# A change to a kernel

A Trainium2 kernel in raw Bass. Each change is traced through the code before it is run; then its result is given, and at the end why.

## The inputs

The reference program's inputs, by name, type and shape:

~~~text
x: float32 [2048, 256]
adj: float32 [2048, 2048]
L0_gnn_Wq: float32 [256, 2048]
L0_gnn_Wk: float32 [256, 2048]
L0_gnn_Wv: float32 [256, 2048]
L0_gnn_Wout: float32 [2048, 256]
L1_gnn_W1: float32 [256, 64]
L1_gnn_W2: float32 [64, 64]
L1_gnn_W3: float32 [256, 64]
L1_gnn_U1: float32 [2, 256, 256]
L1_gnn_U2: float32 [2, 256, 256]
L1_gnn_U3: float32 [2, 256, 256]
L1_gnn_gamma: float32 [256]
L1_gnn_beta: float32 [256]
L2_gnn_W: float32 [256, 256]
L2_gnn_b: float32 [256]
L3_gnn_weight: float32 [256, 256]
~~~

## The kernel

This version passes the check below. Parts that the changes do not touch are left out, as marked.

~~~python
from contextlib import ExitStack
import concourse.bass as bass
from concourse import mybir
F32 = mybir.dt.float32
F16 = mybir.dt.float16
BF16 = mybir.dt.bfloat16
I32 = mybir.dt.int32
U32 = mybir.dt.uint32
ALU = mybir.AluOpType
ACT = mybir.ActivationFunctionType
X = mybir.AxisListType.X
ABSMAX = bass.bass_isa.ReduceOp.absmax
ds = bass.ds
P = 128
N, D, HEADS = 2048, 256, 8
T = N // P
KC = D // P
CH = N // (N // HEADS)
ROWS = N // HEADS
BANK = 512
# ... lines 21 to 23 left out
P_SCALE = 32768.0
VW_SCALE = 2.0 ** -7
LN_EPS = 1e-5
LO_GAIN = 2048.0
DEG_SCALE = 0.25
A_SCALE = 64.0
X_SCALE = 1024.0
# ... lines 31 to 38 left out
class Chain:
    def __init__(self, engine, sem, base=0):
        self.engine, self.sem, self.base, self.n = engine, sem, base, 0
# ... lines 42 to 44 left out
    def wait(self):
        self.engine.wait_ge(self.sem, self.base + self.n)
    def note(self, ins):
        self.n += 1
        ins.then_inc(self.sem, 1)
# ... lines 50 to 62 left out
def build(nc, a, out):
    g = ExitStack()
    def sb(stack, name, shape, dt=F32):
        return stack.enter_context(nc.sbuf_tensor(name, shape, dt))
    def ps(stack, name, shape, dt=F32):
        return stack.enter_context(nc.psum_tensor(name, shape, dt))
    with g:
        def phase(run, *args, **kwargs):
            own = []
            def sem(name):
                own.append(nc.alloc_semaphore(name))
                return own[-1]
            run(nc, sb, ps, sem, *args, **kwargs)
            nc.clear_and_free_semaphores(own)
            nc.all_engine_barrier()
        bias_d = nc.dram_tensor("bias_scratch", (T, P, BW), F32, kind="Internal").ap()
        at_d = nc.dram_tensor("adjT_scratch", (T, P, 2 * N), F16, kind="Internal").ap()
        x_d = nc.dram_tensor("x_scratch", (P, T, D), F32, kind="Internal").ap()
        acc = sb(g, "acc", [P, T, D])
        ident = sb(g, "ident", [P, P])
        am = sb(g, "am", [P, 4])
        winv = sb(g, "winv", [P, 4])
        sc = sb(g, "sc", [P, 8])
        halfp = sb(g, "halfp", [P, T])
        deg = sb(g, "deg", [P, 2, T])
        with ExitStack() as c:
            WH = [sb(c, f"w{n}_hi", [P, KC, N], F16) for n in "qkv"]
            WL = [sb(c, f"w{n}_lo", [P, KC, N], F16) for n in "qkv"]
            hT_hi = sb(c, "hT_hi", [P, KC, N], F16)
            hT_lo = sb(c, "hT_lo", [P, KC, N], F16)
            phase(setup, a, bias_d, acc, ident, am, winv, sc, halfp, WH, WL, hT_hi, hT_lo)
            phase(adjacency, a["adj"], bias_d, at_d, sc, ident, deg)
            phase(attend, a["L0_gnn_Wout"], bias_d, acc, ident, winv, sc, WH, WL, hT_hi, hT_lo)
# ... lines 96 to 108 stand in the diff
                QT, KT = sb(c1, "logit_q", [P, N]), sb(c1, "logit_k", [P, N])
                for step in range(2):
                    X_ = (Y, XA)[step]
                    phase(refresh, f"qk{step}", acc if step == 0 else XA, X_, ident, halfp, norm=(step == 0),
                          logits=(w1, w2, w3, QT, KT), parts=Xp, rows=X_SCALE)
                    phase(nucleus, f"nuc{step}", QT, KT, Xp, XA, ident,
# ... lines 115 to 133 stand in the diff
    dve, pool = sem("setup_dve"), sem("setup_pool")
    extremes, largest, powers, w_hi, stats_done = sem("extremes"), sem("largest"), sem("powers"), sem("w_hi"), sem("stats_done")
    rstd_done, centred, rectified, h_tp, h_hi, h_lo = (sem(s) for s in ("rstd_done", "centred", "rectified", "h_tp", "h_hi", "h_lo"))
    ident_made = sem("ident_made")
    with ExitStack() as c:
        stage = [sb(c, f"w_stage{n}", [P, KC, N]) for n in range(3)]
        hx = sb(c, "hx", [P, T, D])
        stats, mv = sb(c, "stats", [P, T, 6]), sb(c, "mv", [P, T, 2])
        rstd = sb(c, "rstd", [P, T])
        ext = sb(c, "ext", [P, 8])
        wo = acc
        tp = [ps(c, f"h_tp{n}", [P, BANK]) for n in range(2)]
        block = nc.Block()
        with block:
            @block.sync
            def _(sp):
                sp.dma_start(hx[:, :, :], a["x"].rearrange("(t p) d -> p t d", p=P)).then_inc(x_loaded, 16)
                for n, w in enumerate(("Wq", "Wk", "Wv")):
                    sp.dma_start(stage[n][:, :, :], a["L0_gnn_" + w].rearrange("(k p) n -> p k n", p=P)).then_inc(w_loaded[n], 16)
                sp.dma_start(wo[:, :, :], a["L0_gnn_Wout"].rearrange("(t p) d -> p t d", p=P)).then_inc(w_loaded[3], 16)
                sp.wait_ge(extremes, 1)
                for q in range(2):
                    sp.dma_start(acc[:, :, :].rearrange("p (c q) d -> p c q d", q=2)[:, :, q, :],
                                 nodes(a["x"])[:, :, q, :]).then_inc(rest_loaded, 16)
                sp.wait_ge(rest_loaded, 32)
            @block.gpsimd
            def _(pl):
                nc.gpsimd.memset(ident[:, :], 0.0).then_inc(pool, 1)
                pl.wait_ge(pool, 1)
                nc.gpsimd.affine_select(out=ident[:, :], in_=ident[:, :], compare_op=ALU.not_equal, fill=1.0, base=0,
                                        pattern=[[-1, P]], channel_multiplier=1).then_inc(ident_made, 1)
                nc.gpsimd.memset(halfp[:, :], -0.5).then_inc(pool, 1)
                pl.wait_ge(stats_done, 1)
                nc.gpsimd.tensor_scalar(rstd[:, :], mv[:, :, 1], LN_EPS, None, ALU.add).then_inc(pool, 1)
                pl.wait_ge(pool, 3)
                nc.gpsimd.tensor_tensor(rstd[:, :], rstd[:, :], halfp[:, :], ALU.pow).then_inc(rstd_done, 1)
                pl.wait_ge(extremes, 1)
                nc.gpsimd.partition_all_reduce(am[:, :], ext[:, 0:4], P, ABSMAX).then_inc(largest, 1)
# ... lines 172 to 208 left out
            def _(s):
                for t in range(T):
                    s.wait_ge(centred, t + 1)
                    nc.scalar.activation(hx[:, t, :], hx[:, t, :], ACT.Relu, scale=H_SCALE).then_inc(rectified, 1)
                s.wait_ge(powers, 1)
                for n in range(3):
                    nc.scalar.activation(WH[n][:, :, :], stage[n][:, :, :], ACT.Copy, scale=winv[:, n:n + 1]).then_inc(w_hi, 1)
                for b in range(2 * T // 4):
                    k, t0 = b % KC, b // KC * BANK
                    s.wait_ge(h_tp, b + 1)
                    nc.scalar.activation(hT_hi[:, k, t0:t0 + BANK], tp[b % 2][:, :], ACT.Copy).then_inc(h_hi, 1)
            @block.tensor
            def _(pe):
                pe.wait_ge(ident_made, 1)
                pe.wait_ge(rectified, T)
                for b in range(2 * T // 4):
                    k, t0 = b % KC, b // KC * 4
                    if b >= 2:
                        pe.wait_ge(h_lo, b - 1)
                    for t in range(4):
                        last = nc.tensor.transpose(tp[b % 2][:, t * P:(t + 1) * P], hx[:, t0 + t, k * P:(k + 1) * P], ident[:, :])
                    last.then_inc(h_tp, 1)
def adjacency(nc, sb, ps, sem, adj, bias_d, at_d, sc, ident, deg):
    loaded = [sem(f"adj_loaded{q}") for q in range(2)]
    (doubled, zeroed, made, dve, tposed, hi_done, lo_done, summed) = (
        sem("adj_" + s) for s in ("doubled", "zeroed", "made", "dve", "tposed", "hi", "lo", "summed"))
    stored = [sem(f"bias_stored{q}") for q in range(2)]
    at_stored = [sem(f"at_stored{q}") for q in range(2)]
    rows = adj.rearrange("(q p c) m -> c q p m", q=2, p=P, c=CH)
    with ExitStack() as c:
        A = [sb(c, f"adj_rows{q}", [P, N]) for q in range(2)]
        W = [sb(c, f"adj_twice{q}", [P, N]) for q in range(2)]
# ... lines 241 to 243 left out
        AT = [sb(c, f"adjT{q}", [P, 2, T, P], F16) for q in range(2)]
        col = sb(c, "col_parts", [P, T, T])
        twice = sb(c, "row_twice", [P, T])
        TP = [ps(c, f"adj_tp{n}", [P, BANK]) for n in range(4)]
        FREE = 2
        block = nc.Block()
        with block:
            @block.sync
            def _(sp):
                def store(i, q):
                    sp.wait_ge(made, 2 * i + q + 1 + FREE)
                    sp.dma_start(bias_d[ds(2 * i + q, 1), :, :].rearrange("a p m -> p (a m)"), B[q][:, :]).then_inc(stored[q], 16)
                    sp.wait_ge(lo_done, 8 * i + 4 * q + 4 + 4)
                    sp.dma_start(at_d[ds(2 * i + q, 1), :, :].rearrange("a p m -> p (a m)"),
                                 AT[q][:, :, :, :].rearrange("p x m n -> p (x m n)")).then_inc(at_stored[q], 16)
                for q in range(2):
                    sp.dma_start(A[q][:, :], rows[0, q, :, :]).then_inc(loaded[q], 16)
                with sp.Fori(0, CH) as i:
                    for q in range(2):
                        store(i, q)
                for q in range(2):
                    sp.wait_ge(stored[q], 16 * CH + 16)
                    sp.wait_ge(at_stored[q], 16 * CH + 16)
            @block.tensor
            def _(pe):
                with pe.Fori(0, CH) as i:
                    for q in range(2):
                        pe.wait_ge(loaded[q], 16 * i + 16)
                        rows_q = permuted(A[q][:, :])
                        for b in range(4):
                            pe.wait_ge(lo_done, 8 * i + 4 * q + b + 1)
                            for m in range(4):
                                t = 4 * b + m
                                last = nc.tensor.transpose(TP[b][:, m * P:(m + 1) * P], rows_q[:, t // 2, t % 2 * P:(t % 2 + 1) * P], ident[:, :])
                            last.then_inc(tposed, 1)
            @block.scalar
            def _(s):
                def tile(i, q):
                    s.wait_ge(loaded[q], 16 * i + 16)
                    s.wait_ge(made, 2 * i + q + 1)
                    nc.scalar.activation(W[q][:, :], A[q][:, :], ACT.Copy, scale=sc[:, 2:3],
                                         accum_out=twice[:, ds(2 * i + q, 1)]).then_inc(doubled, 1)
                    s.wait_ge(at_stored[q], 16 * i + 16)
                    for b in range(4):
                        s.wait_ge(tposed, 8 * i + 4 * q + b + 1)
                        nc.scalar.activation(AT[q][:, 0, 4 * b:4 * b + 4, :].rearrange("p a b -> p (a b)"), TP[b][:, :], ACT.Copy,
                                             scale=A_SCALE).then_inc(hi_done, 1)
                with s.Fori(0, CH - 1) as i:
                    for q in range(2):
                        tile(i, q)
                        s.wait_ge(doubled, 2 * i + q + 1)
                        s.wait_ge(zeroed, 2 * i + q + 1)
                        s.dma_start(A[q][:, :], rows[ds(i + 1, 1), q, :, :].rearrange("a p m -> p (a m)")).then_inc(loaded[q], 16)
                for q in range(2):
                    tile(CH - 1, q)
# ... lines 299 to 337 left out
def attend(nc, sb, ps, sem, wout, bias_d, acc, ident, winv, sc, WH, WL, hT_hi, hT_lo):
# ... lines 339 to 346 left out
    with ExitStack() as c:
        VT = [sb(c, f"vT_{n}", [P, KC, N], F16) for n in ("hi", "lo")]
        QT = [sb(c, f"qT_{n}", [P, KC, N], F16) for n in ("hi", "lo")]
        KT = [sb(c, f"kT_{n}", [P, KC, N], F16) for n in ("hi", "lo")]
        VW = [sb(c, f"vw_{n}", [P, T, D], F16) for n in ("hi", "lo")]
        WO = [sb(c, f"wo_{n}", [P, KC, D], F16) for n in ("hi", "lo")]
# ... lines 353 to 356 left out
        PT = [[sb(c, f"pT{q}_{n}", [P, T, P], F16) for n in ("hi", "lo")] for q in range(2)]
        small = sb(c, "att_small", [P, 2, 8])
        minus = sb(c, "minus", [P, 1])
        L = [ps(c, f"logits{n}", [P, 2 * BANK]) for n in range(2)]
        VP = [ps(c, f"vw_ps{n}", [P, BANK]) for n in range(2)]
        AV = [ps(c, f"av{n}", [P, D]) for n in range(2)]
# ... lines 363 to 370 left out
        block = nc.Block()
        with block:
# ... lines 373 to 407 left out
            def _(pe):
                def project(h, n):
                    kind = kinds[n]
                    with pe.Fori(0, 2) as u:
# ... lines 412 to 416 left out
                        for b in range(4):
# ... lines 418 to 427 left out
                            else:
                                pe.wait_ge(bank_free, KQV * h + 8 * n + 4 * u + b + 1)
                                for m in range(2):
                                    o = bank[b][:, m * ROWS:(m + 1) * ROWS]
                                    for k in range(KC):
                                        for w, x in ((0, 0), (0, 1), (1, 0)):
                                            W = (WH, WL)[w][kind[0]]
                                            hT = (hT_hi, hT_lo)[x]
                                            last = nc.tensor.matmul(o, W[:, k, ds((4 * u + b) * D + m * P, P)], hT[:, k, ds(h * ROWS, ROWS)],
                                                                    start=(k == 0 and w == x == 0), stop=(k == 1 and w == 1))
                            last.then_inc(proj, 1)
                def qk(i, t, first=None):
                    if first is not None:
                        pe.wait_ge(bank_free, KQV * (first + 1) + BANKS_FREE)
                    for half in range(2):
                        pe.wait_ge(logits_read, 2 * i + half + READS_FREE - 1)
                        for b in range(2):
                            o = L[half][:, b * BANK:(b + 1) * BANK]
                            c0 = half * 2 * BANK + b * BANK
                            for k in range(KC):
                                for w, x in ((0, 0), (0, 1), (1, 0)):
                                    last = nc.tensor.matmul(o, QT[w][:, k, ds(t * P, P)], KT[x][:, k, c0:c0 + BANK],
                                                            start=(k == 0 and w == x == 0), stop=(k == 1 and w == 1))
                        last.then_inc(scores, 1)
                def av(i, par, h):
# ... lines 453 to 456 left out
                    for m in range(T):
                        for w, x in ((0, 0), (0, 1), (1, 0)):
                            last = nc.tensor.matmul(AV[par][:, :], PT[par][w][:, m, :], VW[x][:, m, :],
# ... lines 460 to 619 left out
def prepare(nc, sb, ps, sem, a, deg, scales, ident, ident16, halfp, w1, w2, w3, gb, sc, acc, x_d):
    loaded, stored, dve, bases, powed, vec_done, spread, ratios, largest = (sem("prep_" + s) for s in (
        "loaded", "stored", "dve", "bases", "powed", "vec", "spread", "ratios", "largest"))
    with ExitStack() as c:
# ... lines 624 to 629 left out
        block = nc.Block()
        with block:
            @block.sync
            def _(sp):
                sp.dma_start(row[:, 0:D], a["L1_gnn_gamma"].rearrange("(a d) -> a d", a=1)).then_inc(loaded, 16)
                sp.dma_start(row[:, D:2 * D], a["L1_gnn_beta"].rearrange("(a d) -> a d", a=1)).then_inc(loaded, 16)
                sp.dma_start(w1[:, :, :], a["L1_gnn_W1"].rearrange("(k p) n -> p k n", p=P)).then_inc(loaded, 16)
                for n in range(2):
                    sp.dma_start(w3[:, :, n, :], a["L1_gnn_W3"].rearrange("(k p) n -> p k n", p=P)).then_inc(loaded, 16)
                    sp.dma_start(w2[:, n, :], a["L1_gnn_W2"]).then_inc(loaded, 16)
                sp.dma_start(x_d, acc[:, :, :]).then_inc(stored, 16)
                sp.wait_ge(loaded, 16 * 7)
                sp.wait_ge(stored, 16)
            @block.vector
            def _(v):
                link = Chain(v, dve)
                link(nc.vector.memset(ones[:, :], 1.0))
                link(nc.vector.tensor_scalar(ident16[:, :], ident[:, :], A_SCALE, None, ALU.mult))
                link(nc.vector.tensor_scalar(scales[:, 0:2, :], deg[:, :, :], 1.0, 1e-12, ALU.add, ALU.max))
                link(nc.vector.reciprocal(scales[:, 0:2, :], scales[:, 0:2, :]))
                link(nc.vector.scalar_tensor_tensor(out=ratio[:, :], in0=deg[:, 0, :], scalar=1.0, in1=scales[:, 1, :],
                                                    op0=ALU.add, op1=ALU.mult))
                nc.vector.tensor_reduce(top[:, 0:1], ratio[:, :], X, ALU.max).then_inc(ratios, 1)
                link(nc.vector.tensor_scalar(base[:, 0, :], deg[:, 0, :], 1e-8, None, ALU.add))
                link(nc.vector.tensor_scalar(zero[:, :], deg[:, 0, :], 1.0, 0.0, ALU.add, ALU.is_equal))
                nc.vector.scalar_tensor_tensor(out=base[:, 1, :], in0=deg[:, 0, :], scalar=1.0, in1=zero[:, :],
# ... lines 656 to 658 left out
                nc.vector.tensor_tensor(scales[:, 3, :], scales[:, 3, :], zero[:, :], ALU.mult).then_inc(vec_done, 1)
                v.wait_ge(largest, 1)
                link(nc.vector.tensor_scalar(top[:, 1:2].bitcast(U32), top[:, 1:2].bitcast(U32), 0x7F800000, None, ALU.bitwise_and))
                link(nc.vector.tensor_scalar(sc[:, 7:8], top[:, 1:2], 1.0 / X_SCALE, None, ALU.mult))
                nc.vector.reciprocal(sc[:, 6:7], sc[:, 7:8]).then_inc(vec_done, 1)
                v.wait_ge(loaded, 16 * 7)
                nc.vector.tensor_scalar(w3[:, :, :, :], w3[:, :, :, :], 0.5, None, ALU.mult).then_inc(vec_done, 1)
                v.wait_ge(spread, 1)
                nc.vector.tensor_copy(gb[:, :, :].rearrange("p a d -> p (a d)"), bc[:, :]).then_inc(vec_done, 1)
            @block.gpsimd
            def _(pl):
                pl.wait_ge(bases, 1)
                for n in range(2):
                    last = nc.gpsimd.tensor_tensor(scales[:, 2 + n, :], base[:, n, :], halfp[:, :], ALU.pow)
                last.then_inc(powed, 1)
                pl.wait_ge(ratios, 1)
                nc.gpsimd.partition_all_reduce(top[:, 1:2], top[:, 0:1], P, ABSMAX).then_inc(largest, 1)
            @block.tensor
            def _(pe):
# ... lines 678 to 684 stand in the diff
        w0, w3 = sb(c, "l2_w", [P, KC, D]), sb(c, "l3_w", [P, KC, D])
        row, ones = sb(c, "l2_b_row", [1, D]), sb(c, "l2_ones", [1, P])
        ext, top = sb(c, "l3_ext", [P, 4]), sb(c, "l3_top", [P, 4])
        tp, bc = ps(c, "l2_tp", [P, BANK]), ps(c, "l2_bc", [P, D])
        block = nc.Block()
        with block:
            @block.sync
            def _(sp):
# ... lines 693 to 698 stand in the diff
                pe.wait_ge(loaded, 48)
                pe.wait_ge(one, 1)
                for k in range(KC):
                    for o in range(KC):
                        nc.tensor.transpose(tp[:, k * D + o * P:k * D + (o + 1) * P], w0[:, o, k * P:(k + 1) * P], ident[:, :])
                nc.tensor.matmul(bc[:, :], ones[:, :], row[:, :], start=True, stop=True).then_inc(turned, 1)
            @block.gpsimd
            def _(pl):
                pl.wait_ge(extreme, 1)
                nc.gpsimd.partition_all_reduce(top[:, 0:1], ext[:, 2:3], P, ABSMAX).then_inc(largest, 1)
            @block.vector
            def _(v):
                link = Chain(v, dve)
                nc.vector.memset(ones[:, :], 1.0).then_inc(one, 1)
                link.note(nc.vector.tensor_scalar(l2_in[:, :], scales[:, 2, :], DEG_SCALE, None, ALU.mult))
                v.wait_ge(loaded, 48)
                link(nc.vector.tensor_reduce(ext[:, 0:1], w3[:, :, :], mybir.AxisListType.XY, ALU.max, apply_absolute_value=True))
                nc.vector.tensor_scalar(ext[:, 2:3], ext[:, 0:1], 1e-30, None, ALU.max).then_inc(extreme, 1)
                v.wait_ge(turned, 1)
                nc.vector.tensor_copy(wT[:, :, :].rearrange("p k d -> p (k d)"), tp[:, :]).then_inc(copied, 1)
                nc.vector.tensor_copy(bb[:, :], bc[:, :]).then_inc(copied, 1)
                v.wait_ge(largest, 1)
                link(nc.vector.tensor_scalar(top[:, 0:1].bitcast(U32), top[:, 0:1].bitcast(U32), 0x7F800000, None, ALU.bitwise_and))
                link(nc.vector.tensor_scalar(top[:, 1:2], top[:, 0:1], 1.0 / 64.0, None, ALU.mult))
                link(nc.vector.reciprocal(top[:, 2:3], top[:, 1:2]))
                link.note(nc.vector.tensor_scalar(l3_in[:, :], scales[:, 3, :], top[:, 2:3], None, ALU.mult))
                link.note(nc.vector.tensor_scalar(l3_out[:, :], scales[:, 3, :], top[:, 1:2], None, ALU.mult))
def normalize_onto(nc, sb, ps, sem, name, src, halfp, gb, add, stored):
    stats_done, rstd_done, dve, scaled, shifted, loaded, summed = (
        sem(f"{name}_{s}") for s in ("stats_done", "rstd_done", "dve", "scaled", "shifted", "loaded", "summed"))
    with ExitStack() as c:
        stats, mv, rstd = sb(c, name + "_stats", [P, T, 6]), sb(c, name + "_mv", [P, T, 2]), sb(c, name + "_rstd", [P, T])
        block = nc.Block()
        with block:
            @block.sync
            def _(sp):
                sp.dma_start(add[:, :, :], stored).then_inc(loaded, 16)
            @block.gpsimd
            def _(pl):
                pl.wait_ge(stats_done, 1)
                nc.gpsimd.tensor_tensor(rstd[:, :], rstd[:, :], halfp[:, :], ALU.pow).then_inc(rstd_done, 1)
                pl.wait_ge(loaded, 16)
                for t in range(T):
                    nc.gpsimd.tensor_tensor(add[:, t, :], add[:, t, :], gb[:, 1, :], ALU.add).then_inc(shifted, 1)
            @block.vector
            def _(v):
                link = Chain(v, dve)
                normalize_stats(nc, v, link, src, stats, mv)
                nc.vector.tensor_scalar(rstd[:, :], mv[:, :, 1], LN_EPS, None, ALU.add).then_inc(stats_done, 1)
                for t in range(T):
                    nc.vector.scalar_tensor_tensor(out=src[:, t, :], in0=src[:, t, :], scalar=mv[:, t, 0:1], in1=gb[:, 0, :],
                                                   op0=ALU.subtract, op1=ALU.mult).then_inc(scaled, 1)
                v.wait_ge(rstd_done, 1)
                v.wait_ge(scaled, T)
                for t in range(T):
                    v.wait_ge(shifted, t + 1)
                    nc.vector.scalar_tensor_tensor(out=add[:, t, :], in0=src[:, t, :], scalar=rstd[:, t:t + 1], in1=add[:, t, :],
                                                   op0=ALU.mult, op1=ALU.add).then_inc(summed, 1)
def refresh(nc, sb, ps, sem, name, src, dst, ident, halfp, norm=False, weight=None, onto=None, logits=None,
            parts=None, rows=None, bias=None, lo_gain=None):
    (stats_done, rstd_done, dve, centred, ready, tp_s, xt_s, prod_s, u_read, q_s, q_read, w_loaded, scaled, biased, w2_s, w2_read) = (
        sem(f"{name}_{s}") for s in ("stats_done", "rstd_done", "dve", "centred", "ready", "turned", "xT", "product", "u_read",
                                     "qk", "qk_read", "w_loaded", "scaled", "biased", "w2", "w2_read"))
    QUAD = 4
    QUADS = T // QUAD
    turn = weight is not None or logits is not None
    with ExitStack() as c:
# ... lines 766 to 769 left out
        if turn:
            xT = [sb(c, f"{name}_xT{n}", [P, KC, BANK]) for n in range(2)]
            TP = [[ps(c, f"{name}_tp{n}{k}", [P, BANK]) for k in range(KC)] for n in range(2)]
        if weight is not None:
            W = sb(c, name + "_w", [P, KC, D])
            U = [ps(c, f"{name}_u{n}", [P, BANK]) for n in range(2)]
        if logits is not None:
            w1, w2, w3, QT, KT = logits
            Q, K = ps(c, name + "_q", [64, BANK]), ps(c, name + "_k", [P, BANK])
            w2x, w3x = w2[:, :, :].rearrange("p a n -> p (a n)"), w3[:, :, :, :].rearrange("p k a n -> p k (a n)")
        block = nc.Block()
        with block:
            if weight is not None:
                @block.sync
                def _(sp):
                    sp.dma_start(W[:, :, :], weight.rearrange("(k p) d -> p k d", p=P)).then_inc(w_loaded, 16)
            @block.gpsimd
            def _(pl):
                if norm:
                    pl.wait_ge(stats_done, 1)
                    nc.gpsimd.tensor_tensor(rstd[:, :], rstd[:, :], halfp[:, :], ALU.pow).then_inc(rstd_done, 1)
                if bias is not None:
                    for t in range(T):
                        pl.wait_ge(centred, t + 1)
                        nc.gpsimd.tensor_tensor(bias[0][:, t, :], bias[0][:, t, :], bias[1][:, :], ALU.add).then_inc(biased, 1)
            if turn:
                @block.tensor
                def _(pe):
                    def turned(b):
                        if norm:
                            pe.wait_ge(ready, QUAD * b + QUAD)
                        if b >= 2:
                            pe.wait_ge(xt_s, KC * (b - 1))
                        for k in range(KC):
                            for m in range(QUAD):
                                last = nc.tensor.transpose(TP[b % 2][k][:, m * P:(m + 1) * P], dst[:, QUAD * b + m, k * P:(k + 1) * P], ident[:, :])
                        last.then_inc(tp_s, 1)
                    def products(b):
                        pe.wait_ge(xt_s, KC * (b + 1))
                        x = xT[b % 2]
                        if weight is not None:
                            if b:
                                pe.wait_ge(u_read, QUAD * b)
                            for m in range(QUAD):
                                for k in range(KC):
                                    last = nc.tensor.matmul(U[m // 2][:, m % 2 * D:(m % 2 + 1) * D], x[:, k, m * P:(m + 1) * P], W[:, k, :],
                                                            start=(k == 0), stop=(k == 1))
                        if logits is not None:
                            if b:
                                pe.wait_ge(q_read, 2 * b)
                            for o, w in ((Q, w1[:, :, :]), (K, w3x)):
                                for k in range(KC):
                                    last = nc.tensor.matmul(o[:, :], w[:, k, :], x[:, k, :], start=(k == 0), stop=(k == 1))
                        last.then_inc(prod_s, 1)
# ... lines 824 to 836 left out
            def _(s):
                for b in range(QUADS + 2):
# ... lines 839 to 848 left out
                    if parts and b >= 2:
                        for t in range(QUAD * (b - 2), QUAD * (b - 1)):
# ... lines 851 to 854 left out
                            nc.scalar.activation(rest[:, t, :], dst[:, t, :], ACT.Copy,
                                                 scale=rows if isinstance(rows, float) else rows[:, t:t + 1]).then_inc(scaled, 1)
            @block.vector
            def _(v):
                link = Chain(v, dve)
                def read(b):
                    v.wait_ge(prod_s, b + 1)
                    if weight is not None:
# ... lines 863 to 872 left out
                def cut(b):
                    tiles = range(QUAD * b, QUAD * b + QUAD)
                    v.wait_ge(scaled, QUAD * b + QUAD)
                    for t in tiles:
                        link.note(nc.vector.tensor_copy(parts[0][:, t, :], rest[:, t, :]))
                    link.wait()
                    for t in tiles:
                        to = parts[1] if lo_gain is None else rest
                        link.note(nc.vector.tensor_tensor(to[:, t, :], rest[:, t, :], parts[0][:, t, :], ALU.subtract))
                    if lo_gain is not None:
                        link.wait()
                        for t in tiles:
                            link.note(nc.vector.tensor_scalar(parts[1][:, t, :], rest[:, t, :], lo_gain, None, ALU.mult))
                if norm:
                    normalize_stats(nc, v, link, src, stats, mv)
                    nc.vector.tensor_scalar(rstd[:, :], mv[:, :, 1], LN_EPS, None, ALU.add).then_inc(stats_done, 1)
                    v.wait_ge(rstd_done, 1)
                    for t in range(T):
                        nc.vector.tensor_scalar(dst[:, t, :], src[:, t, :], mv[:, t, 0:1], rstd[:, t:t + 1],
                                                ALU.subtract, ALU.mult).then_inc(centred, 1)
                for b in range(QUADS):
                    if turn:
                        read(b)
                    if parts and b:
                        cut(b - 1)
                if parts:
                    cut(QUADS - 1)
                if logits is not None:
# ... lines 901 to 913 stand in the diff
        PR = [ps(c, f"{name}_pr{m}", [P, BANK]) for m in range(2)]
        TP = [ps(c, f"{name}_tp{n}", [P, BANK]) for n in range(2)]
# ... lines 916 to 943 stand in the diff
                    if weight is None:
                        return
                    pe.wait_ge(xs_s, t + 1 + FREE)
                    pe.wait_ge(u_free, t + 1)
                    for k in range(KC):
                        last = nc.tensor.transpose(TP[b][:, k * P:(k + 1) * P], xs[b][:, k * P:(k + 1) * P], ident[:, :])
                    last.then_inc(tp_s, 1)
                    pe.wait_ge(xt_s, t + 1)
# ... lines 952 to 965 stand in the diff
                def scale_rows(t, b):
                    s.wait_ge(prod, t + 1)
                    s.wait_ge(u_free, t + 1)
                    nc.scalar.activation(xs[b][:, :], PR[b][:, 0:D], ACT.Relu if weight is None else ACT.Copy,
                                         scale=rsc[:, 0, ds(t, 1)]).then_inc(xs_s if lo_gain is None else first_s, 1)
                def weighted(t, b):
                    if weight is None:
                        return
                    s.wait_ge(tp_s, t + 1)
                    nc.scalar.activation(xT[b][:, :], TP[b][:, 0:D], ACT.Copy).then_inc(xt_s, 1)
                s.wait_ge(u_free, FREE)
                scale_rows(0, 0)
                with s.Fori(0, T // 2 - 1) as j:
                    scale_rows(2 * j + 1, 1)
                    weighted(2 * j, 0)
                    scale_rows(2 * j + 2, 0)
                    weighted(2 * j + 1, 1)
# ... lines 983 to 986 left out
            def _(v):
                link = Chain(v, dve)
                link(nc.vector.tensor_scalar(rsc[:, 0, :], rows, 1.0 / (scale * A_SCALE), None, ALU.mult))
                link(nc.vector.tensor_scalar(rsc[:, 1, :], rsc[:, 0, :], 1.0 / (lo_gain or 1.0), None, ALU.mult))
                nc.vector.memset(xs[0][:, :], 0.0).then_inc(xs_s, FREE)
                v.wait_ge(xs_s, FREE)
                nc.vector.memset(xs[0][:, :], 0.0).then_inc(u_free, FREE)
                v.wait_ge(u_free, FREE)
                def here(x, t):
                    return x[:, ds(t, 1), :].rearrange("p a d -> p (a d)")
                def scaled(t, b):
                    if lo_gain is not None:
                        v.wait_ge(first_s, t + 1)
                        nc.vector.scalar_tensor_tensor(out=xs[b][:, :], in0=PR[b][:, D:2 * D], scalar=rsc[:, 1, ds(t, 1)], in1=xs[b][:, :],
                                                       op0=ALU.mult, op1=ALU.add).then_inc(xs_s, 1)
                    if weight is None:
                        v.wait_ge(xs_s, t + 1 + FREE)
                        nc.vector.tensor_tensor(here(target, t), here(target, t), xs[b][:, :], ALU.add).then_inc(u_free, 1)
                def add(t, b):
                    if weight is not None:
                        v.wait_ge(u_s, t + 1)
                        nc.vector.tensor_tensor(here(target, t), here(target, t), UP[b][:, 0:D], ALU.add).then_inc(u_free, 1)
# ... lines 1009 to 1017 left out
def nucleus(nc, sb, ps, sem, name, QT, KT, parts, out, ident, diffusion):
    weights, at_d, scales, ident16, y, sc, Xp, Xf, Xb, step = diffusion
    jobs = [(Xp, 2)] if step == 0 else [(Xf, 1), (Xb, 1)]
    (u_loaded, hi_loaded, lo_loaded, s_prod, rsc_s, xs_s, parts_s, rest_cut, s_tp, s_xt, weighted, y_s) = (
        sem(f"{name}_{s}") for s in ("u_loaded", "at_hi", "at_lo", "s_product", "row_scales", "xs", "xs_hi", "xs_lo", "xs_turned",
                                     "xs_T", "weighted", "y"))
    (scores, peaked, exped, masked_s, rs_s, tp_s, hi_s, rest_s, lo_s, prod_s, out_s, minus_made) = (
        sem(f"{name}_{s}") for s in ("scores", "peaked", "exped", "masked", "kept_inverse", "turned", "hi", "rest", "lo", "product",
                                     "out", "minus_made"))
    (asked, flagged, pchain) = (sem(f"{name}_{s}") for s in ("asked", "flagged", "pool_chain"))
    C = CUTS[step]
    LAST = T - G
    RING = (4, 1)[step]
    with ExitStack() as c:
# ... lines 1032 to 1036 left out
        PT = [sb(c, f"{name}_pT{n}", [P, T, P], F16) for n in ("hi", "lo")]
# ... lines 1038 to 1059 left out
        U = sb(c, name + "_u", [P, FACTORS, KC, D])
# ... lines 1061 to 1063 left out
        L = [ps(c, f"{name}_l{n}", [P, N]) for n in range(2)]
        TP = [L[1][:, n * BANK:(n + 1) * BANK] for n in range(2)]
        SP = L[1][:, 3 * BANK:4 * BANK]
        PR = [L[1][:, 2 * BANK:2 * BANK + D], SP[:, 0:D]]
# ... lines 1068 to 1071 left out
        block = nc.Block()
        with block:
            @block.sync
            def _(sp):
                for n, u in enumerate(weights):
                    sp.dma_start(U[:, n, :, :], u.rearrange("(k p) d -> p k d", p=P)).then_inc(u_loaded, 16)
                for t in range(T):
                    if t:
                        sp.wait_ge(s_prod, len(jobs) * t)
                    sp.dma_start(AH[:, :, :].rearrange("p m n -> p (m n)"), at_d[t, :, 0:N]).then_inc(hi_loaded, 16)
                    sp.dma_start(AL[:, :, :].rearrange("p m n -> p (m n)"), at_d[t, :, N:2 * N]).then_inc(lo_loaded, 16)
            @block.tensor
            def _(pe):
                def diffuse_tile(t):
# ... lines 1086 to 1092 left out
                    for n, (rows, _) in enumerate(jobs):
# ... lines 1094 to 1098 left out
                        for part in rows:
                            last = nc.tensor.matmul(o, ident16[:, :], part[:, t, :], start=False, stop=(part is rows[1]))
                        last.then_inc(s_prod, 1)
                    pe.wait_ge(xs_s, 2 * t + 2)
                    for r in range(2):
                        for k in range(KC):
                            last = nc.tensor.transpose(TP[0][:, r * D + k * P:r * D + (k + 1) * P], xs[:, t % RING, r, k * P:(k + 1) * P], ident[:, :])
                    for k in range(KC if FACTORS == 3 else 0):
                        last = nc.tensor.transpose(TP[1][:, k * P:(k + 1) * P], out[:, t, k * P:(k + 1) * P], ident[:, :])
# ... lines 1108 to 1116 left out
                def logits(g, k):
# ... lines 1118 to 1120 left out
                    for b in range(4):
                        last = nc.tensor.matmul(scores_in(i)[:, b * BANK:(b + 1) * BANK], QT[:, i * P:(i + 1) * P], KT[:, b * BANK:(b + 1) * BANK],
                                                start=True, stop=True)
                    last.then_inc(scores, 1)
                def multiply(g, k):
# ... lines 1126 to 1129 left out
                    def turn(q):
                        if 4 * i + q:
                            pe.wait_ge(hi_s, 4 * i + q)
                        for m in range(4):
                            last = nc.tensor.transpose(TP[0][:, m * P:(m + 1) * P], tokens(q, m), ident[:, :])
# ... lines 1135 to 1144 left out
                    def times(q):
                        pe.wait_ge(lo_s, 4 * i + q + 1)
                        for m in range(4 * q, 4 * q + 4):
                            for x, y in ((0, 0), (0, 1), (1, 0)):
                                last = nc.tensor.matmul(PR[k % 2], PT[x][:, m, :], parts[y][:, m, :],
# ... lines 1150 to 1169 left out
                def last_tiles():
                    def turn(k, q):
# ... lines 1172 to 1178 left out
                        for m in range(4):
                            last = nc.tensor.transpose(L[0][:, q * BANK + m * P:q * BANK + (m + 1) * P],
# ... lines 1181 to 1185 left out
                    for k in range(G):
                        i = LAST + k
                        pe.wait_ge(out_s, i - 1)
                        for q in range(4):
                            pe.wait_ge(lo_s, 4 * i + q + 1)
                            for m in range(4 * q, 4 * q + 4):
                                for x, y in ((0, 0), (0, 1), (1, 0)):
                                    last = nc.tensor.matmul(PR[k % 2], PT[x][:, m, :], parts[y][:, m, :],
# ... lines 1194 to 1300 left out
            def _(pl):
                link = Chain(pl, pchain)
                def spread(n):
                    pl.wait_ge(asked, n)
                    link(nc.gpsimd.partition_all_reduce(got[:, :], ask[:, :], P, ABSMAX))
                    nc.gpsimd.tensor_copy(flag[:, :], got[:, :]).then_inc(flagged, 1)
                for n in range((9, 4)[step]):
                    spread(n + 1)
# ... lines 1309 to 1681 left out
    stored = sem("out_stored")
    block = nc.Block()
    with block:
        @block.sync
        def _(sp):
            for q in range(2):
                sp.dma_start(nodes(out)[:, :, q, :], acc[:, :, :].rearrange("p (c q) d -> p c q d", q=2)[:, :, q, :]).then_inc(stored, 16)
            sp.wait_ge(stored, 32)
_INS = ["x", "adj", "L0_gnn_Wq", "L0_gnn_Wk", "L0_gnn_Wv", "L0_gnn_Wout", "L1_gnn_W1", "L1_gnn_W2", "L1_gnn_W3", "L1_gnn_U1",
        "L1_gnn_U2", "L1_gnn_U3", "L1_gnn_gamma", "L1_gnn_beta", "L2_gnn_W", "L2_gnn_b", "L3_gnn_weight"]
def kernel(**inputs):
# ... lines 1693 to 1698 left out
    for name in _INS:
        a = _np.ascontiguousarray(inputs[name])
        arrays[f"in_{name}_dram"] = a
        args[name] = nc.dram_tensor(f"in_{name}_dram", a.shape, _mybir.dt.from_np(a.dtype), kind="ExternalInput").ap()
# ... lines 1703 to 1706 left out
~~~

## The check

Each version is built for the chip and then run in the instruction-level simulator with its race detector on. The run must end, and the outputs must be finite and agree with the reference within bounds. A version can fail by a data race, a semaphore race, a deadlock, NaN or inf, wrong values, a read of memory that it has not written, or a refusal by the build. The simulator fills memory that was never written with NaN and refuses most reads of bytes that still belong to an earlier tile.

## Change 1, to the kernel above

~~~diff
--- before.py
+++ after.py
@@ -96,13 +96,13 @@
         scales = sb(g, "scales", [P, 4, T])
         ident16 = sb(g, "ident16", [P, P], BF16)
         with ExitStack() as c:
-            w1, w3 = sb(c, "w1", [P, KC, 64]), sb(c, "w3", [P, KC, 2, 64])
-            w2 = sb(c, "w2", [64, 2, 64])
             gb = sb(c, "gamma_beta", [P, 2, D])
             Y = sb(c, "y", [P, T, D])
             XA = acc
-            phase(prepare, a, deg, scales, ident, ident16, halfp, w1, w2, w3, gb, sc, acc, x_d)
             with ExitStack() as c1:
+                w1, w3 = sb(c1, "w1", [P, KC, 64]), sb(c1, "w3", [P, KC, 2, 64])
+                w2 = sb(c1, "w2", [64, 2, 64])
+                phase(prepare, a, deg, scales, ident, ident16, halfp, w1, w2, w3, gb, sc, acc, x_d)
                 Xp = [sb(c1, f"x_{n}", [P, T, D], F16) for n in ("hi", "lo")]
                 Xf = [sb(c1, f"xf_{n}", [P, T, D], F16) for n in ("hi", "lo")]
                 Xb = [sb(c1, f"xb_{n}", [P, T, D], F16) for n in ("hi", "lo")]
@@ -115,19 +115,21 @@
                           ([a["L1_gnn_U1"][step], a["L1_gnn_U2"][step]] + [a["L1_gnn_U3"][0]] * step, at_d, scales, ident16, Y, sc,
                            Xp, Xf, Xb, step))
                 phase(refresh, "u3", XA, XA, ident, halfp, weight=a["L1_gnn_U3"][1], onto=Y)
-            phase(normalize_onto, "l1out", Y, halfp, gb, acc, x_d)
-        with ExitStack() as c:
-            H = sb(c, "h", [P, T, D])
-            wT = sb(c, "l2_wT", [P, KC, D])
+            H = Y
+            AT = sb(c, "adjT", [P, T, 2, T, P], F16)
+            at_here = [nc.alloc_semaphore(f"adjT_here{t}") for t in range(T)]
+            wT = gb
             bb = sb(c, "l2_bias", [P, D])
             l2_in, l3_in, l3_out = (sb(c, n, [P, T]) for n in ("l2_in", "l3_in", "l3_out"))
             Hq = [sb(c, f"h_{n}", [P, T, D], F16) for n in ("hi", "lo")]
-            phase(last_weights, a, ident, wT, bb, scales, l2_in, l3_in, l3_out)
+            phase(normalize_onto, "l1out", Y, halfp, gb, acc, x_d)
+            phase(last_weights, a, ident, wT, bb, scales, l2_in, l3_in, l3_out, at_d, AT, at_here)
             phase(refresh, "l2h", acc, H, ident, halfp, norm=True, parts=Hq, rows=l2_in[:, :], bias=(acc, bb), lo_gain=LO_GAIN)
-            phase(diffuse, "l2d", at_d, ident, None, acc, Hq, DEG_SCALE, scales[:, 2, :], wT, LO_GAIN)
+            phase(diffuse, "l2d", AT, at_here, ident, None, acc, Hq, DEG_SCALE, scales[:, 2, :], wT, LO_GAIN)
             phase(refresh, "l3h", acc, H, ident, halfp, norm=True, weight=a["L3_gnn_weight"], parts=Hq, rows=l3_in[:, :])
-            phase(diffuse, "l3d", at_d, ident, ident16, acc, Hq, 1.0, l3_out[:, :], None, None)
+            phase(diffuse, "l3d", AT, at_here, ident, ident16, acc, Hq, 1.0, l3_out[:, :], None, None)
         phase(finish, acc, out)
+        nc.clear_and_free_semaphores(at_here)
 def setup(nc, sb, ps, sem, a, bias_d, acc, ident, am, winv, sc, halfp, WH, WL, hT_hi, hT_lo):
     w_loaded = [sem(f"{w}_loaded") for w in ("wq", "wk", "wv", "wout")]
     x_loaded, rest_loaded = sem("x_loaded"), sem("rest_loaded")
@@ -678,7 +680,7 @@
                 pe.wait_ge(loaded, 16 * 7)
                 pe.wait_ge(dve, 1)
                 nc.tensor.matmul(bc[:, :], ones[:, :], row[:, :], start=True, stop=True).then_inc(spread, 1)
-def last_weights(nc, sb, ps, sem, a, ident, wT, bb, scales, l2_in, l3_in, l3_out):
+def last_weights(nc, sb, ps, sem, a, ident, wT, bb, scales, l2_in, l3_in, l3_out, at_d, AT, at_here):
     loaded, turned, copied, one, dve, extreme, largest = (
         sem("lastw_" + s) for s in ("loaded", "turned", "copied", "one", "dve", "extreme", "largest"))
     with ExitStack() as c:
@@ -693,6 +695,8 @@
                 sp.dma_start(w3[:, :, :], a["L3_gnn_weight"].rearrange("(k p) n -> p k n", p=P)).then_inc(loaded, 16)
                 sp.dma_start(w0[:, :, :], a["L2_gnn_W"].rearrange("(k p) n -> p k n", p=P)).then_inc(loaded, 16)
                 sp.dma_start(row[:, :], a["L2_gnn_b"].rearrange("(a d) -> a d", a=1)).then_inc(loaded, 16)
+                for t in range(T):
+                    sp.dma_start(AT[:, t, :, :, :].rearrange("p x m n -> p (x m n)"), at_d[t, :, :]).then_inc(at_here[t], 16)
                 sp.wait_ge(loaded, 48)
             @block.tensor
             def _(pe):
@@ -901,13 +905,11 @@
                     for b in range(QUADS):
                         v.wait_ge(w2_s, b + 1)
                         nc.vector.tensor_copy(QT[:, b * BANK:(b + 1) * BANK], TP[b // 2][b % 2][:, :]).then_inc(w2_read, 1)
-def diffuse(nc, sb, ps, sem, name, at_d, ident, ident16, target, parts, scale, rows, weight, lo_gain):
-    at_loaded = [sem(f"{name}_at_loaded{n}") for n in range(2)]
+def diffuse(nc, sb, ps, sem, name, AT, at_here, ident, ident16, target, parts, scale, rows, weight, lo_gain):
     prod, first_s, xs_s, tp_s, xt_s, u_s, u_free, dve = (sem(f"{name}_{s}") for s in (
         "product", "first", "scaled", "turned", "xt", "weighted", "free", "dve"))
     FREE = 2
     with ExitStack() as c:
-        AT = [sb(c, f"{name}_at{n}", [P, 2, T, P], F16) for n in range(2)]
         xs = [sb(c, f"{name}_xs{n}", [P, D]) for n in range(2)]
         xT = [sb(c, f"{name}_xT{n}", [P, D]) for n in range(2)]
         rsc = sb(c, f"{name}_row_scales", [P, 2, T])
@@ -916,28 +918,21 @@
         UP = [ps(c, f"{name}_up{n}", [P, BANK]) for n in range(2)]
         block = nc.Block()
         with block:
-            @block.sync
-            def _(sp):
-                with sp.Fori(0, T // 2) as j:
-                    for b in range(2):
-                        sp.wait_ge(xs_s, 2 * j + b + 1)
-                        sp.dma_start(AT[b][:, :, :, :].rearrange("p x m n -> p (x m n)"),
-                                     at_d[ds(2 * j + b, 1), :, :].rearrange("a p m -> p (a m)")).then_inc(at_loaded[b], 16)
             @block.tensor
             def _(pe):
-                def multiply(t, b, half):
-                    pe.wait_ge(at_loaded[b], 16 * (half + 1))
+                def multiply(t, b):
+                    pe.wait_ge(at_here[t], 16)
                     pe.wait_ge(xs_s, t + 1)
                     low_sum = 0 if lo_gain is None else 1
                     for o, pairs in enumerate([[(0, 0), (1, 0)] + [(0, 1)] * (1 - low_sum), [(0, 1)] * low_sum]):
                         for m in range(T if pairs else 0):
                             for x, y in pairs:
-                                last = nc.tensor.matmul(PR[b][:, o * D:(o + 1) * D], AT[b][:, x, m, :], parts[y][:, m, :],
+                                last = nc.tensor.matmul(PR[b][:, o * D:(o + 1) * D], AT[:, t, x, m, :], parts[y][:, m, :],
                                                         start=(m == 0 and (x, y) == pairs[0]),
                                                         stop=(ident16 is None and m == T - 1 and (x, y) == pairs[-1]))
                     if ident16 is not None:
                         for y, part in enumerate(parts):
-                            last = nc.tensor.matmul(PR[b][:, 0:D], ident16[:, :], part[:, ds(t, 1), :].rearrange("p a d -> p (a d)"),
+                            last = nc.tensor.matmul(PR[b][:, 0:D], ident16[:, :], part[:, t, :],
                                                     start=False, stop=(y == 1))
                     last.then_inc(prod, 1)
                 def weigh(t, b):
@@ -952,14 +947,10 @@
                     for k in range(KC):
                         last = nc.tensor.matmul(UP[b][:, 0:D], xT[b][:, k * P:(k + 1) * P], weight[:, k, :], start=(k == 0), stop=(k == 1))
                     last.then_inc(u_s, 1)
-                multiply(0, 0, 0)
-                with pe.Fori(0, T // 2 - 1) as j:
-                    multiply(2 * j + 1, 1, j)
-                    weigh(2 * j, 0)
-                    multiply(2 * j + 2, 0, j + 1)
-                    weigh(2 * j + 1, 1)
-                multiply(T - 1, 1, T // 2 - 1)
-                weigh(T - 2, 0)
+                multiply(0, 0)
+                for t in range(1, T):
+                    multiply(t, t % 2)
+                    weigh(t - 1, (t - 1) % 2)
                 weigh(T - 1, 1)
             @block.scalar
             def _(s):
~~~

### Trace

1. Hunks in order.
   - `build`, first part: `w1`, `w3`, `w2` and the `prepare` phase move from `c` into `c1`.
   - `build`, second part: `H = Y`, `wT = gb`. A new `AT` [P, T, 2, T, P] F16 and 16 semaphores `at_here` appear. `bb`, `l2_in`, `l3_in`, `l3_out` and `Hq` now sit in the same `c` as `gb` and `Y`, and `normalize_onto` runs after them. `at_here` is cleared after `finish`.
   - `last_weights`: new arguments, and 16 loads from `at_d` into `AT`.
   - `diffuse`: its `AT`, `at_loaded` and sync block go. `multiply` waits on `at_here[t]` and indexes `AT[:, t, x, m, :]`. The PE loop is unrolled.

2. Moved weights. Does any user of `w1`, `w2`, `w3` lie outside `c1`? The uses are `prepare` and `logits=(w1, w2, w3, QT, KT)` in the `qk` refresh, both inside `c1`. `u3` takes `a["L1_gnn_U3"][1]` instead. `prepare` waits `loaded, 16 * 7` before it ends, and `phase` puts `all_engine_barrier` before `Xp` and the rest reuse its temporary bytes. Closed.

3. SBUF space, in bytes per partition.
   - `g`: `acc` 16384, `ident` 512, `am` 16, `winv` 16, `sc` 32, `halfp` 64, `deg` 128, `scales` 256, `ident16` 256. Sum 17664.
   - `c`: `gb` 2048, `Y` 16384, `AT` 16·2·16·128·2 = 131072, `bb` 1024, three [P, T] tiles 192, `Hq` 2·8192 = 16384. Sum 167104.
   - Held: 184768.
   - `c1` has exited before `AT` is allocated, so `Xp`, `QT` and the others do not count.

4. The largest phase on top of that is `l3h`. `xT` is 2·2·512·4 = 8192, and `W` is 2048. Lines 766 to 769 are left out, but later lines use `stats` (384 by the shape in `normalize_onto`), `mv` 128, `rstd` 64 and `rest`, indexed over all T tiles of D, 16384 in fp32. Sum 27200; total 211968, which is about 800 under. `l2h` has no `xT` or `W` and needs 16960. `last_weights` needs 4096 + 1024 + 512 + 32 = 5664. `diffuse` needs 2048 + 2048 + 128 = 4224. The sum fits, with a thin margin that rests on four unseen lines. The 2048 bytes of `w1`, `w2`, `w3` would have overrun it, and they are gone by then.

5. Alias `wT = gb`. Could `gb` be overwritten while still read? Its last readers are in `normalize_onto`: `gb[:, 1, :]` on GpSimd and `gb[:, 0, :]` on VectorE. The write is `tensor_copy(wT[:, :, :]...)` in `last_weights`, the next phase, behind the barrier. Shapes agree: [P, 2, D] against [P, KC, D] with KC = 2. The reader `weight[:, k, :]` in `l2d` comes two barriers later. No later reader wants gamma or beta.

6. Alias `H = Y`. `normalize_onto` reads and scales `Y` in place and sums into `acc`. Then `l2h` writes `dst = H` from `acc`. Y's values are dead once `normalize_onto` ends, and `l3h` rewrites H again from `acc`. The diffuse phases take `Hq`, not H. Distinct bytes from `acc`, so `bias=(acc, bb)` is unaffected.

7. The loads. `at_d[t, :, :]` is [P, 2N] with 2N = 4096 F16; the destination row is 2·16·128 = 4096. The order "x m n" equals the one in `adjacency`'s store, so `AT[:, t, x, m, :]` names the block that `AT[b][:, x, m, :]` held. The source is complete: `adjacency`'s sync ends with waits on `at_stored[q]` at `16 * CH + 16`, before that phase's barrier. Each load has its own semaphore, as the Trainium skill advises for in-flight slots.

8. The phase ends with `sp.wait_ge(loaded, 48)` only, so up to 16 loads can still be landing during `l2h`. Does anything in `l2h` use those bytes? `AT` is held by `c` to the end of the block, and `l2h`'s tiles are allocated beside it. Does `phase` clear the semaphores too early? `own` holds only those from `sem(...)`; `at_here` comes from `nc.alloc_semaphore` directly and stays allocated. Closed for both bytes and semaphores.

9. Readers. In `l2d`, `multiply(0, 0)` waits `at_here[0]` >= 16, `multiply(7, 1)` waits `at_here[7]`, and `multiply(15, 1)` waits `at_here[15]`. 16 is the full increment, so all data has landed. In `l3d` the values are still 16, and nothing rewrites `AT`; the waits pass at once. The final clear follows the barriers of `l3d` and `finish`, so every increment was met by a PE wait long before it.

10. Removed sync block. It waited `xs_s` >= 2j + b + 1 before reloading a slot, to protect `AT[b]` from overwriting. With no reload that protection has no object. Does PR's protection survive? `multiply(t, b)` keeps `pe.wait_ge(xs_s, t + 1)`. `xs_s` starts at FREE = 2: t = 0 and t = 1 pass. t = 2 needs 3, which is tile 0 scaled out of PR[0]. t = 15 needs 16, tile 13 done with PR[1]. With `lo_gain` the increment sits on the VectorE op that reads the second half of PR, after ScalarE's first. So no bank of PR is written while it is being read.

11. PE order. Before: multiply 0, then pairs 1, weigh 0, 2, weigh 1, and so on to 14, weigh 13, then 15, weigh 14, weigh 15. After: multiply 0; t = 1 gives multiply(1, 1), weigh(0, 0); t = 8 gives multiply(8, 0), weigh(7, 1); t = 15 gives multiply(15, 1), weigh(14, 0); then weigh(15, 1). Identical, with the same slots.

12. Can that order block against ScalarE's `Fori`? ScalarE does scale 0, then scale 1, weighted 0, scale 2, weighted 1. Scale 1 needs `prod` 2, from multiply 1, issued before weigh 0. Weigh 0 needs `xs_s` 3, from scale 0. Scale 2 needs `prod` 3 and `u_free` 3; the latter comes from add 0, which follows weigh 0. Multiply 2 needs `at_here[2]` 16, from a load issued in `last_weights`, and `xs_s` 3. No cycle. In `l3d`, `weigh` returns at once.

13. Operands: `AT[:, t, x, m, :]` is [128, 128] F16, unit step, partitions from dim 0. `part[:, t, :]` is the same slice as the old `ds(t, 1)` form. The name "adjT" differs from "adjT0" and "adjT1". The semaphores live in `l2h` are 16 + 16, below the 256 on the core, of which some are reserved.

14. Weighing up: no reader is left without a full wait, and both aliases are parted by barriers. The riskiest new access is PE's read of `AT[:, t, x, m, :]`, loaded two phases earlier without a wait in that phase; `pe.wait_ge(at_here[t], 16)` closes it. What remains is the SBUF margin of about 800 bytes in `l3h`, with part of its allocation left out. The forecast is a pass, with a refusal for space as the main alternative.

Verdict before the run: it passes the check (chance of passing: 84 in 100).

### Result

The version passed the check. It also gave the right result on a Trainium2 chip.

## Why change 1 passed

A near version failed with a semaphore race:

~~~text
SemaphoreRace: SP (I-21185) increments semaphore 100:out_stored from 0 to 16 but is not ordered after Pool (I-21181), which cleared it: on hardware the increment may land before that and be discarded.
~~~

From that version to this one:

~~~diff
--- before.py
+++ after.py
@@ -129,6 +129,6 @@
             phase(refresh, "l3h", acc, H, ident, halfp, norm=True, weight=a["L3_gnn_weight"], parts=Hq, rows=l3_in[:, :])
             phase(diffuse, "l3d", AT, at_here, ident, ident16, acc, Hq, 1.0, l3_out[:, :], None, None)
-            nc.clear_and_free_semaphores(at_here)
         phase(finish, acc, out)
+        nc.clear_and_free_semaphores(at_here)
 def setup(nc, sb, ps, sem, a, bias_d, acc, ident, am, winv, sc, halfp, WH, WL, hT_hi, hT_lo):
     w_loaded = [sem(f"{w}_loaded") for w in ("wq", "wk", "wv", "wout")]
~~~

The easiest place to break was the release of the sixteen `at_here` semaphores. They come from `nc.alloc_semaphore` directly, so `phase` does not clear them. Only `phase` follows its `nc.clear_and_free_semaphores(own)` with `nc.all_engine_barrier()`; the bare `nc.clear_and_free_semaphores(at_here)` has no barrier behind it.

In the near version that bare call stood just before `phase(finish, acc, out)`. `finish` calls `sem("out_stored")`, and its first SP instructions are DMAs that increment it. The message names semaphore 100 as `out_stored`, cleared by Pool I-21181 and incremented by SP I-21185 with no order between them. Semaphore 100 was likely one of the numbers just freed from `at_here`. On hardware, per the message, the increment may be lost; `sp.wait_ge(stored, 32)` would then never pass (not run).

In the passing version the call comes after `finish`, whose phase ends with its own clear and barrier. No printed line of `build` allocates a semaphore after it. The clear also comes after every PE wait on `at_here`, since the phase barriers of `l3d` and `finish` stand between.

The deciding rule comes from the message: a cleared semaphore may be incremented again only by an instruction ordered after the clear.

The trace in hindsight. One clause is wrong, without effect on the verdict: step 12 takes `xs_s` 3 "from scale 0", but in `l2d`, the only diffuse phase that weighs, ScalarE's scale increments `first_s` and the VectorE op behind it increments `xs_s`, as step 10 says. The run ended, so no cycle arises there. Step 9 came nearest to the near version's fault: "The final clear follows the barriers of `l3d` and `finish`". That orders the clear after the waits, but the trace never asked what may reuse a freed number after a clear with no barrier, which is what the near version broke. Step 14 accordingly named another access as the riskiest. The sums recount: 184768 held, 27200 for `l3h`, about 800 left; `xs_s` for t = 15 is 16, with tile 13 done. Step 4 rested on left-out lines for its allocations; the build's success settles that `l3h` fits. The pass also bears out, in the simulator and in the one chip run, the two aliases, the loads that may outlast `last_weights`, and the unrolled order.

To carry over. When a change allocates semaphores outside the helper that clears them and then adds a barrier, check both sides of their clear: that all waits precede it, and that no later allocation can reuse the number before a barrier orders it.
